# A change to a kernel

A Trainium2 kernel in raw Bass. Each change is traced through the code before it is run; then its result is given, and at the end why.

## The inputs

From the reference program:

~~~python
kernel_name = 'mk_adaln_ffn_d2_seqx_r4_bd91c2'
~~~

The reference program's inputs, by name, type and shape:

~~~text
x: float32 [128, 64, 1024]
cond_128: float32 [128, 128]
fside_S_0: float32 [64]
L0_cond_W0: float32 [128, 128]
L0_cond_b0: float32 [128]
L0_cond_W1: float32 [128, 128]
L0_cond_b1: float32 [128]
L0_cond_W2: float32 [128, 8]
L0_cond_b2: float32 [8]
L0_cond_weight: float32 [8, 64, 64, 1]
L0_cond_bias_k: float32 [8, 64]
L0_ffn_W_base: float32 [1024, 1024]
L0_ffn_b_base: float32 [1024]
L0_ffn_W_gate: float32 [8, 1024]
L0_ffn_W_thr: float32 [1, 1024]
L0_ffn_b_thr: float32 [1]
L0_ffn_A: float32 [8, 16, 1024]
L0_ffn_B: float32 [8, 1024, 16]
L1_cond_weight: float32 [64, 16, 9]
L1_cond_c_weight: float32 [64, 128]
L1_ffn_gate_w: float32 [8, 1024]
L1_ffn_base_w: float32 [1024, 1024]
L1_ffn_base_b: float32 [1024]
L1_ffn_lora_A: float32 [8, 16, 1024]
L1_ffn_lora_B: float32 [8, 1024, 16]
~~~

## The kernel

This version passes the check below. Parts that the changes do not touch are left out, as marked.

~~~python
import concourse.bass as bass
from concourse import mybir
from contextlib import ExitStack
F32 = mybir.dt.float32
F32R = mybir.dt.float32r
U32 = mybir.dt.uint32
ALU = mybir.AluOpType
ACT = mybir.ActivationFunctionType
AX = mybir.AxisListType
P = 128
C = 64
H = 1024
KT = H // P
HB = 512
# ... lines 15 to 17 left out
G, GC = 4, 16
TAPS, REACH = 9, 4
BR = 8
Q = H // BR
EIGHTHS = ((0, 3), (3, 6), (6, 8))
BANK0 = tuple(a * H // BR for a, _ in EIGHTHS)
UP_EIGHTHS = (0, 1, 2, 6, 3, 4, 5, 7)
BANKN = tuple((b - a) * H // BR for a, b in EIGHTHS)
NW = H + NAG[0]
BG = P // GC
SHIFT_ROWS = ((0, 112), (112, P - 1))
SHIFTS = 16 * len(SHIFT_ROWS)
STORE0 = 16 * (1 + BG)
# ... lines 31 to 37 stand in the diff
CH = H // NC
def bcast(ap, axis, n):
    v = ap.unsqueeze(axis)
    shape = list(v.shape)
    shape[axis] = n
    return v.broadcast_to(shape)
def build(nc, x, condw, condr, mixw, l0w, l0b, l0B, convw, l1w, l1b, l1B, out):
    NT = x.shape[0]
    STEPS = NT // P
    STORED0 = STORE0 * (STEPS // 2)
    x1 = nc.dram_tensor("x1_scratch", [NT, H], F32).ap()
    x1b = nc.dram_tensor("x1_block_scratch", [NT, H], F32).ap()
    rows = nc.dram_tensor("row_scratch", [2, STEPS, P], F32).ap()
    atts = nc.dram_tensor("att_scratch", [2, STEPS, MODES], F32).ap()
    with ExitStack() as ctx:
        def sb(name, shape, dt=F32):
            return ctx.enter_context(nc.sbuf_tensor(name, shape, dt))
        def sem(name):
            return ctx.enter_context(nc.semaphore(name))
        stage = sb("stage", [P, KT, NW])
        Whi, Wlo = sb("Whi", [P, KT, NW], F32R), sb("Wlo", [P, KT, NW], F32R)
        Bhi, Blo = sb("Bhi", [P, 2, H], F32R), sb("Blo", [P, 2, H], F32R)
        CT = sb("CT", [P, G, 2, 2, P], F32R)
        shifted = sb("shifted", [P, 2, HB])
        bias = sb("bias", [P, H])
        Xraw = sb("Xraw", [P, 2, H])
        Xhi, Xlo = sb("Xhi", [P, H], F32R), sb("Xlo", [P, H], F32R)
        Y = sb("Y", [P, H])
        Yhi, Ylo = sb("Yhi", [P, 2, H], F32R), sb("Ylo", [P, 2, H], F32R)
        res = sb("res", [P, 2, H])
        outb = sb("outb", [P, 2, H])
        row = sb("row", [P, 2, P])
        attb = sb("attb", [P, STEPS, MODES])
        mixbuf = sb("mixbuf", [P, 2, MODES * C])
        mixT, prod = (mixbuf[:, i, :].rearrange("p (k o) -> p k o", k=MODES) for i in range(2))
        side = mixbuf[:, :, :]
        agg = sb("agg", [P, C])
        M = sb("M", [P, 2, P], F32R)
# ... lines 76 to 78 left out
        ident = sb("ident", [P, P])
        iota = sb("iota", [P, E_])
        small = sb("small", [P, 64])
        idx = sb("idx", [P, E_], U32)
        nmax, den, rec = small[:, 0:1], small[:, 2:4], small[:, 4:6]
        texp, wsum, guard, rguard = small[:, 6:7], small[:, 7:8], small[:, 8:9], small[:, 9:10]
        nbthr, m8 = small[:, 10:11], small[:, 16:24]
        eg, adapted, wrelu, wts = small[:, 24:32], small[:, 32:40], small[:, 40:48], small[:, 48:56]
        diff, idxf, e2, s2, r2 = small[:, 1:2], small[:, 56:58], small[:, 58:59], small[:, 59:60], small[:, 60:61]
        hot2, hot12 = small[:, 24:32], small[:, 32:40]
# ... lines 89 to 94 stand in the diff
        conds = outb[:, 1, 0:condw.shape[1]]
# ... lines 96 to 108 stand in the diff
        craw = flat[:, H:H + G * 2 * P].rearrange("p (g w n) -> p g w n", g=G, w=2)
        b0raw = outb[:, 0, :]
        cond_in, condr_in, mix_in = sem("cond_in"), sem("condr_in"), sem("mix_in")
        b0_in, bias_in = sem("b0_in"), sem("bias_in")
        w_in = [sem(f"w_in{k}") for k in range(KT)]
# ... lines 114 to 119 stand in the diff
        base_tile = sem("base_tile")
        x_loaded = [sem(f"x_loaded{p}") for p in range(2)]
        g_loaded = [sem(f"g_loaded{p}") for p in range(2)]
        r_loaded = [sem(f"r_loaded{p}") for p in range(2)]
        row_loaded = [sem(f"row_loaded{p}") for p in range(2)]
        stored = [sem(f"stored{p}") for p in range(2)]
        side_zero, side_out, side_in, y_sum = sem("side_zero"), sem("side_out"), [sem(f"side_in{h}") for h in range(2)], sem("y_sum")
        x_hi, x_lo = sem("x_hi"), sem("x_lo")
        prod_ready, agg_ready, m_hi, m_lo = sem("prod_ready"), sem("agg_ready"), sem("m_hi"), sem("m_lo")
        mixed, y_part, y_chunk, yhi_half, ylo_half = sem("mixed"), sem("y_part"), sem("y_chunk"), sem("yhi_half"), sem("ylo_half")
        base_done, ag_copied = sem("base_done"), sem("ag_copied")
        nmax_ready, exp_ready, gate0 = sem("nmax_ready"), sem("exp_ready"), sem("gate0")
        m8_ready, diff_ready, exp2_ready, gate1 = sem("m8_ready"), sem("diff_ready"), sem("exp2_ready"), sem("gate1")
        hw_ready, tr_done, ht_hi, ht_lo = sem("hw_ready"), sem("tr_done"), sem("ht_hi"), sem("ht_lo")
        wts_ready, up_done = sem("wts_ready"), sem("up_done")
        res_ready, rest_added, o_done = sem("res_ready"), sem("rest_added"), sem("o_done")
        def as_f32(ap):
            return ap.bitcast(F32)
# ... lines 138 to 157 left out
        def _(sp):
            def load_x(j, par, layer):
                n = 2 * j + par
                if layer == 0:
                    sp.dma_start(Xraw[:, par, 0:H], x[bass.ds(n * P, P), :]).then_inc(x_loaded[par], 16)
                else:
                    sp.dma_start(Xraw[:, par, :], x1b[bass.ds((n - STEPS) * P, P), :]).then_inc(g_loaded[par], 16)
                sp.dma_start(row[:, par, :], rows[layer, bass.ds(n - layer * STEPS, 1), :].rearrange("a t -> (a t)")
                             .partition_broadcast(P)).then_inc(row_loaded[par], 16)
            sp.dma_start(conds, condw).then_inc(cond_in, 16)
            sp.dma_start(Xraw[:, 0, 0:H], x[0:P, :]).then_inc(x_loaded[0], 16)
# ... lines 169 to 192 stand in the diff
                n = 2 * j + par
                if lay2 is not None:
                    sp.wait_ge(x_hi, n + 1)
                    sp.wait_ge(x_lo, n + 1)
                    if lay == 0:
                        sp.wait_ge(res_ready, n + 1)
                    sp.wait_ge(y_chunk, NC * n + NC)
                    if lay2 == 1:
                        sp.wait_ge(stored[par], STORE0 * (j - STEPS // 2 + 2))
# ... lines 202 to 209 stand in the diff
                        to = craw[r * GC:(r + 1) * GC, :, :, :].rearrange("p g w (t o) -> p g w t o", o=GC)
                        t0, t1 = max(0, r - REACH), min(BR, r + REACH + 1)
                        u0 = t0 + REACH - r
                        sp.dma_start(to[:, :, 0, t0:t1, :], convw[:, :, u0:u0 + t1 - t0, :]).then_inc(conv_in, 16)
                        if r < REACH:
                            t0, t1, u0 = r + REACH, BR, 0
                        else:
                            t0, t1, u0 = 0, r - REACH + 1, BR + REACH - r
                        sp.dma_start(to[:, :, 1, t0:t1, :], convw[:, :, u0:u0 + t1 - t0, :]).then_inc(conv_in, 16)
                if isinstance(j, int) and n == STEPS - 1:
                    sp.dma_start(bias[:, :], l1b.partition_broadcast(P)).then_inc(bias_in, 16)
# ... lines 221 to 225 left out
                if isinstance(j, int) and n in (1, STEPS - 2):
                    if n > 1:
                        sp.wait_ge(s_hi, 3)
                        sp.wait_ge(s_loP, 2)
                    for k in range(0, KT // 2) if n == 1 else range(KT // 2, KT):
                        sp.dma_start(stage[:, k, 0:H + NAG[1]], l1w.rearrange("(p k) n -> p k n", p=P)[:, k, :])\
                            .then_inc(w_in[k], 16)
                if lay1 == 1:
                    sp.dma_start(res[:, 1 - par, :], x1[bass.ds((n + 1 - STEPS) * P, P), :])\
                        .then_inc(r_loaded[1 - par], 16)
            def shift(j, par, h):
                m = 2 * j + par - STEPS
                sp.wait_ge(side_out, NC * m + NC)
                if isinstance(m, int) and m == 0:
# ... lines 240 to 244 left out
            def store(j, par, layer):
# ... lines 246 to 248 left out
                sp.dma_start(to[bass.ds((n - layer * STEPS) * P, P), :], outb[:, par, :]).then_inc(stored[par], 16)
                if layer == 0:
                    blocks = x1b[bass.ds(n * P, P), :].rearrange("(r i) (b q) -> b i r q", r=BR, b=BG)
                    for b in range(BG):
                        sp.dma_start(blocks[b], outb[b * GC:(b + 1) * GC, par, :].rearrange("p (r q) -> p r q", r=BR))\
                            .then_inc(stored[par], 16)
            run(sp, step)
            store(STEPS - 1, 1, 1)
            for par in range(2):
# ... lines 258 to 263 stand in the diff
                               pattern=[[-1, P]], channel_multiplier=1).then_inc(consts, 1)
            for e in range(E_):
# ... lines 266 to 271 stand in the diff
                pool.wait_ge(w_hi, KT * layer + k + 1)
                w = H + NAG[layer]
                for i in range(PIECES):
                    piece = slice(i * w // PIECES, (i + 1) * w // PIECES)
                    last = pool.tensor_tensor(Wlo[:, k, piece], stage[:, k, piece], as_f32(Whi[:, k, piece]),
                                              ALU.subtract)
                last.then_inc(w_loP, 1)
            def low_x(j, par, layer):
                n = 2 * j + par
                w = H // PIECES
                pool.wait_ge(x_hi, n + 1)
                for i in range(PIECES):
                    piece = slice(i * w, (i + 1) * w)
# ... lines 285 to 294 stand in the diff
                n = 2 * j + par
                if layer == 0:
                    pool.wait_ge(x_loaded[par], 16 * (j + 1))
                    if not (isinstance(j, int) and j == 0):
                        pool.wait_ge(o_done, n - 1)
                    for i in range(PIECES):
                        r = slice(i * BR // PIECES, (i + 1) * BR // PIECES)
                        last = pool.tensor_tensor(res[:, par, :].rearrange("p (r q) -> p r q", r=BR)[:, r, :],
                                                  Xraw[:, par, 0:H].rearrange("p (q r) -> p r q", r=BR)[:, r, :],
                                                  bias[:, :].rearrange("p (r q) -> p r q", r=BR)[:, r, :], ALU.add)
                    last.then_inc(res_ready, 1)
                else:
                    if isinstance(j, int) and n == STEPS:
                        pool.wait_ge(bias_in, 32)
                    pool.wait_ge(r_loaded[par], 16 * (j - STEPS // 2 + 1))
                    for i in range(PIECES):
                        piece = slice(i * H // PIECES, (i + 1) * H // PIECES)
                        last = pool.tensor_tensor(res[:, par, piece], res[:, par, piece], bias[:, piece], ALU.add)
                    last.then_inc(res_ready, 1)
            residual(0, 0, 0)
            def step(j, par, lay0, lay, lay1, lay2):
# ... lines 316 to 323 stand in the diff
                        split_lo(k, 1)
                if lay2 is not None:
                    low_x(j + 1, par, lay2)
                if isinstance(j, int) and n == STEPS - 1:
                    for k in range(KT // 2 + 1, KT, 2):
                        split_lo(k, 1)
                if lay1 is not None:
                    residual(*after(j, par), lay1)
                if isinstance(j, int) and n == 1:
                    pool.wait_ge(s_hi, 2)
                    pool.tensor_tensor(Blo[:, 1, :], b1raw, as_f32(Bhi[:, 1, :]), ALU.subtract).then_inc(s_loP, 1)
                    pool.wait_ge(s_hi, 3)
                    pool.tensor_tensor(CT[:, :, 1, :, :], craw, as_f32(CT[:, :, 0, :, :]), ALU.subtract)\
                        .then_inc(s_loP, 1)
# ... lines 338 to 344 stand in the diff
                n = 2 * j + par
                if layer == 0:
                    act.wait_ge(x_loaded[par], 16 * (j + 1))
                else:
                    act.wait_ge(g_loaded[par], 16 * (j - STEPS // 2 + 1))
                if not (isinstance(n, int) and n == 0):
                    act.wait_ge(mixed, NC * n)
                nc.scalar.copy(Xhi[:, :], Xraw[:, par, :]).then_inc(x_hi, 1)
            def high_m(n):
                act.wait_ge(agg_ready, n + 1)
                nc.scalar.copy(M[0:C, 0, 0:C], agg[0:C, :])
                nc.scalar.copy(M[C:P, 0, C:P], agg[C:P, :]).then_inc(m_hi, 1)
            def split_y(j, par, layer, halves):
                n = 2 * j + par
                if 0 in halves and not (isinstance(j, int) and j == 0):
                    act.wait_ge(base_done, n - 1)
                for h in halves:
                    if layer == 0:
                        act.wait_ge(y_chunk, NC * n + 2 * h + 2)
                    else:
                        act.wait_ge(y_sum, 2 * (n - STEPS) + h + 1)
                    nc.scalar.copy(Yhi[:, par, h * HB:(h + 1) * HB], Y[:, h * HB:(h + 1) * HB])\
                        .then_inc(yhi_half, 1)
            def copy_side(j, par, chunks):
                m = 2 * j + par - STEPS
                for c in chunks:
                    act.wait_ge(y_chunk, NC * (m + STEPS) + c + 1)
                    if c == 0:
                        if isinstance(m, int) and m == 0:
                            act.wait_ge(agg_ready, STEPS)
# ... lines 375 to 379 left out
            def split_w(k, layer):
                act.wait_ge(w_in[k], 16 * (layer + 1))
                if layer:
                    if k < KT - 1:
                        act.wait_ge(base_tile, k + 1)
                    else:
# ... lines 386 to 396 stand in the diff
                                     accum_out=sum2[:, a:a + 1]).then_inc(act_cond, 1)
            act.wait_ge(consts, 3)
# ... lines 399 to 410 stand in the diff
            def step(j, par, lay0, lay, lay1, lay2):
                n = 2 * j + par
                last_of_0 = isinstance(j, int) and n == STEPS - 1
                if lay0 is not None:
                    weigh(*before(j, par), lay0)
                if lay1 == 0:
                    split_y(*after(j, par), 0, range(0, 1))
                    if lay2 is not None:
                        high_x(j + 1, par, lay2)
                    if lay0 is not None:
                        high_ht(*before(j, par))
                    split_y(*after(j, par), 0, range(1, 2))
                    if lay2 == 0:
                        high_m(n + 2)
                elif last_of_0:
                    split_w(0, 1)
                    split_w(1, 1)
                    copy_side(*after(j, par), range(0, 2))
                    split_w(2, 1)
                    copy_side(*after(j, par), range(2, NC))
                    split_w(3, 1)
                    high_ht(*before(j, par))
                    high_x(j + 1, par, lay2)
                    split_w(4, 1)
                    split_y(*after(j, par), 1, range(0, 1))
                    split_w(5, 1)
                    split_w(6, 1)
                    split_y(*after(j, par), 1, range(1, 2))
                    split_w(7, 1)
                elif lay1 == 1:
                    copy_side(*after(j, par), range(NC))
                    high_ht(*before(j, par))
                    if lay2 is not None:
                        high_x(j + 1, par, lay2)
                    split_y(*after(j, par), 1, range(2))
                else:
                    high_ht(*before(j, par))
                if isinstance(j, int) and n == 1:
                    act.wait_ge(l1s_in, 16)
                    nc.scalar.copy(Bhi[:, 1, :], b1raw).then_inc(s_hi, 1)
                    act.wait_ge(conv_in, 16 * 2 * BR)
                    nc.scalar.copy(CT[:, :, 0, :, :], craw).then_inc(s_hi, 1)
# ... lines 453 to 470 left out
        def _(dve):
            def mixing_matrix(n):
                nc.vector.tensor_tensor(prod, mixT, bcast(attv(n), 2, C), ALU.mult)\
                    .then_inc(prod_ready, 1)
                dve.wait_ge(prod_ready, n + 1)
                if not (isinstance(n, int) and n == 0):
                    dve.wait_ge(m_hi, n)
                nc.vector.tensor_reduce(agg[:, :], prod.rearrange("p k o -> p o k"), AX.X, ALU.add)\
                    .then_inc(agg_ready, 1)
            def low_m(n):
                dve.wait_ge(agg_ready, n + 1)
                dve.wait_ge(m_hi, n + 1)
                nc.vector.tensor_tensor(M[0:C, 1, 0:C], agg[0:C, :], as_f32(M[0:C, 0, 0:C]), ALU.subtract)
                nc.vector.tensor_tensor(M[C:P, 1, C:P], agg[C:P, :], as_f32(M[C:P, 0, C:P]), ALU.subtract)\
                    .then_inc(m_lo, 1)
            def attv(n):
                if isinstance(n, int):
                    return attb[:, n, :]
# ... lines 489 to 496 stand in the diff
                    if not (isinstance(n, int) and n == 0):
                        dve.wait_ge(yhi_half, 2 * n + (h - 1 if layer == 0 else 0))
                    if layer == 0:
                        bank = psT[:, c % 2, :].rearrange("p (b s n) -> p b s n", b=2, s=2)
                        y = Y[:, c * CH:(c + 1) * CH].rearrange("p (b n) -> p b n", b=2)
                        nc.vector.tensor_tensor(y, bank[:, :, 0, :], bcast(row[:, par, :], 1, 2), ALU.add).then_inc(y_part, 1)
                        dve.wait_ge(y_part, NC * n + c + 1)
                        nc.vector.tensor_tensor(y, bank[:, :, 1, :], y, ALU.add).then_inc(y_chunk, 1)
                    else:
                        bank = psT[:, c % 2, :].rearrange("p (b s t o) -> p b s t o", b=2, s=2, t=BR)
                        y = Y[:, :].rearrange("p (t b o) -> p b t o", t=BR, b=BG)[:, 2 * c:2 * c + 2]
                        add = bcast(row[:, par, c * 2 * GC:(c + 1) * 2 * GC].rearrange("p (b o) -> p b o", b=2), 2, BR)
                        nc.vector.tensor_tensor(y, bank[:, :, 0], add, ALU.add).then_inc(y_chunk, 1)
            def add_shifted(j, par, h):
                m = 2 * j + par - STEPS
                dve.wait_ge(side_in[h], SHIFTS * (m + 1))
                dve.wait_ge(y_chunk, NC * (m + STEPS) + NC)
                y = Y[:, h * HB:(h + 1) * HB]
                nc.vector.tensor_tensor(y, shifted[:, h, :], y, ALU.add).then_inc(y_sum, 1)
            def split_y(j, par, layer, halves):
                n = 2 * j + par
                for h in halves:
                    dve.wait_ge(yhi_half, 2 * n + h + 1)
                    nc.vector.tensor_tensor(Ylo[:, par, h * HB:(h + 1) * HB], Y[:, h * HB:(h + 1) * HB],
                                            as_f32(Yhi[:, par, h * HB:(h + 1) * HB]), ALU.subtract)\
                        .then_inc(ylo_half, 1)
            def split_w(k, layer):
                dve.wait_ge(w_hi, KT * layer + k + 1)
                w = H + NAG[layer]
                nc.vector.tensor_tensor(Wlo[:, k, 0:w], stage[:, k, 0:w], as_f32(Whi[:, k, 0:w]), ALU.subtract)\
                    .then_inc(w_lo, 1)
            def add_rest(j, par):
                n = 2 * j + par
                r0, r1 = EIGHTHS[2]
                rest = res[:, par, r0 * Q:r1 * Q]
                dve.wait_ge(res_ready, n + 1)
                nc.vector.tensor_tensor(rest, psB[:, 3 * par + 2, 0:BANKN[2]], rest, ALU.add).then_inc(rest_added, 1)
            def emit(j, par, layer):
# ... lines 535 to 537 left out
                if not (isinstance(j, int) and j == 0):
                    dve.wait_ge(stored[par], STORE0 * j if layer == 0 else STORED0 + 16 * (j - STEPS // 2))
                to = outb[:, par, :].rearrange("p (r q) -> p r q" if layer == 0 else "p (q r) -> p r q", r=BR)
                for b, (r0, r1) in enumerate(EIGHTHS):
                    if b < 2:
                        product = psB[:, 3 * par + b, 0:BANKN[b]].rearrange("p (r q) -> p r q", q=Q)
                    else:
                        product = psB[:, 3 * par:3 * par + 2, BANKN[0]:HB]
                    last = nc.vector.tensor_tensor(
                        to[:, r0:r1, :], product,
                        res[:, par, :].rearrange("p (r q) -> p r q", r=BR)[:, r0:r1, :], ALU.add)
                last.then_inc(o_done, 1)
            dve.wait_ge(condr_in, 16)
            dve.wait_ge(mm_cond, 4)
            nc.vector.tensor_tensor(lg, psG[0:STEPS, 128:144].rearrange("p (a k) -> p a k", a=2),
# ... lines 553 to 588 stand in the diff
                nc.vector.tensor_reduce(nmax, logits, AX.X, ALU.max, negate=True).then_inc(nmax_ready, 1)
                dve.wait_ge(exp_ready, n + 1)
                nc.vector.tensor_scalar(den[:, 1:2], texp, 1.0, 8.0, ALU.add, ALU.mult).then_inc(gate0, 1)
                dve.wait_ge(gate0, g + 1)
                nc.vector.reciprocal(rec, den).then_inc(gate0, 1)
                dve.wait_ge(gate0, g + 2)
                nc.vector.tensor_scalar(adapted, eg, rec[:, 0:1], rec[:, 1:2], ALU.mult, ALU.subtract)\
                    .then_inc(gate0, 1)
                dve.wait_ge(gate0, g + 3)
                nc.vector.tensor_scalar(wrelu, adapted, 0.0, 0.0, ALU.max, ALU.add, accum_out=wsum).then_inc(gate0, 1)
                dve.wait_ge(gate0, g + 4)
                nc.vector.scalar_tensor_tensor(guard, wsum, 0.0, wsum, ALU.is_equal, ALU.add).then_inc(gate0, 1)
                dve.wait_ge(gate0, g + 5)
                nc.vector.reciprocal(rguard, guard).then_inc(gate0, 1)
                dve.wait_ge(gate0, g + 6)
                return nc.vector.tensor_scalar(wts, wrelu, rguard, 2.0, ALU.mult, ALU.mult)
            def gates1(j, par, logits):
# ... lines 606 to 609 left out
                nc.vector.tensor_tensor(diff, m8[:, 1:2], m8[:, 0:1], ALU.subtract).then_inc(diff_ready, 1)
# ... lines 611 to 614 left out
                nc.vector.tensor_scalar(s2, e2, 1.0, None, ALU.add).then_inc(gate1, 1)
                dve.wait_ge(gate1, g + 3)
                nc.vector.reciprocal(r2, s2).then_inc(gate1, 1)
                nc.vector.tensor_scalar(hot2, iota[:, :], idxf[:, 1:2], e2, ALU.is_equal, ALU.mult).then_inc(gate1, 1)
                dve.wait_ge(gate1, g + 5)
                nc.vector.scalar_tensor_tensor(hot12, iota[:, :], idxf[:, 0:1], hot2, ALU.is_equal, ALU.add)\
                    .then_inc(gate1, 1)
                dve.wait_ge(gate1, g + 6)
                return nc.vector.tensor_scalar(wts, hot12, r2, 2.0, ALU.mult, ALU.mult)
            def weigh(j, par, layer):
                n = 2 * j + par
                w = NAG[layer]
                bank = psB[:, 3 * par + 2, BANKN[2]:BANKN[2] + w]
# ... lines 628 to 632 left out
                if not (isinstance(n, int) and n == 0):
                    dve.wait_ge(tr_done, n)
                nc.vector.tensor_tensor(hw[:, :].rearrange("p (e r) -> p e r", e=E_),
                                        ag[:, 0:ER].rearrange("p (e r) -> p e r", e=E_),
                                        bcast(wts, 2, R_), ALU.mult).then_inc(hw_ready, 1)
            def low_ht(j, par):
                n = 2 * j + par
                dve.wait_ge(ht_hi, n + 1)
                nc.vector.tensor_tensor(HTlo[:, :], turned(par), as_f32(HThi[:, :]), ALU.subtract).then_inc(ht_lo, 1)
            def step(j, par, lay0, lay, lay1, lay2):
                n = 2 * j + par
# ... lines 644 to 649 stand in the diff
                        mixing_matrix(n + 2)
                    evacuate_y(*after(j, par), 0, range(2, 3))
                    split_y(*after(j, par), 0, range(0, 1))
                    evacuate_y(*after(j, par), 0, range(3, NC))
                    if lay0 is not None:
                        low_ht(*before(j, par))
                        add_rest(*before(j, par))
                    split_y(*after(j, par), 0, range(1, 2))
                    if lay2 == 0:
                        low_m(n + 2)
                    if lay0 is not None:
                        emit(*before(j, par), lay0)
                elif last_of_0:
                    evacuate_y(*after(j, par), 1, range(NC))
                    split_w(0, 1)
                    split_w(2, 1)
# ... lines 666 to 668 left out
                    split_y(*after(j, par), 1, range(0, 1))
                    emit(*before(j, par), lay0)
                    add_shifted(*after(j, par), 1)
                    split_y(*after(j, par), 1, range(1, 2))
                elif lay1 == 1:
                    evacuate_y(*after(j, par), 1, range(0, 2))
                    if isinstance(j, int) and n == STEPS:
                        split_w(4, 1)
                    evacuate_y(*after(j, par), 1, range(2, NC))
                    if isinstance(j, int) and n == STEPS:
                        split_w(6, 1)
# ... lines 680 to 683 left out
                    split_y(*after(j, par), 1, range(0, 1))
                    add_shifted(*after(j, par), 1)
                    split_y(*after(j, par), 1, range(1, 2))
# ... lines 687 to 696 left out
        def _(pe):
            mm = nc.tensor.matmul
            def mix(j, par, layer, c):
                n = 2 * j + par
                if c == 0:
# ... lines 702 to 706 left out
                    elif isinstance(j, int) and n == STEPS:
                        pe.wait_ge(s_hi, 3)
                        pe.wait_ge(s_loP, 2)
                if layer == 1 and not (isinstance(j, int) and n == STEPS and c < 2):
                    pe.wait_ge(side_out, NC * (n - STEPS) + c - 1)
                elif not (isinstance(n, int) and n == 0 and c < 2):
                    pe.wait_ge(y_chunk, NC * n + c - 1)
                for t in range(2):
# ... lines 715 to 717 left out
                    if layer == 0:
                        mm(to, Xhi[:, xs], M[:, :, :].rearrange("p s n -> p (s n)"), start=True, stop=False)
                        last = mm(to[:, 0:P], Xlo[:, xs], M[:, 0, :], start=False, stop=True)
                    else:
                        hi, lo = (CT[:, k % G, s, :, :].rearrange("p w n -> p (w n)") for s in range(2))
                        mm(to, Xhi[:, xs], hi, start=True, stop=False)
                        mm(to, Xhi[:, xs], lo, start=False, stop=False)
                        last = mm(to, Xlo[:, xs], hi, start=False, stop=True)
                last.then_inc(mixed, 1)
            def base(j, par, layer, k):
                n = 2 * j + par
                if k % (KT // 2) == 0:
                    pe.wait_ge(yhi_half, 2 * n + 1 + 2 * k // KT)
                    pe.wait_ge(ylo_half, 2 * n + 1 + 2 * k // KT)
                if k == 0 and not (isinstance(j, int) and j == 0):
# ... lines 733 to 739 stand in the diff
                        cols = BANKN[b] + (NAG[layer] if b == 2 else 0)
                        last = mm(psB[:, 3 * par + b, 0:cols], y, w[:, k, BANK0[b]:BANK0[b] + cols],
                                  start=(k == 0 and y is yh and w is Whi), stop=(k == KT - 1 and y is yl))
                if isinstance(j, int) and n == STEPS - 1 and k < KT - 1:
                    last.then_inc(base_tile, 1)
                if k == KT - 1:
                    last.then_inc(base_done, 1)
            def turn(j, par):
                n = 2 * j + par
                pe.wait_ge(hw_ready, n + 1)
                if isinstance(n, int) and n == 0:
                    pe.wait_ge(consts, 1)
                mm(turned(par), hw[:, :], ident[:, :], start=True, stop=True, is_transpose=True).then_inc(tr_done, 1)
            def up(j, par, layer):
                n = 2 * j + par
                if isinstance(n, int) and n == 0:
                    pe.wait_ge(s_hi, 1)
                    pe.wait_ge(s_lo, 1)
                pe.wait_ge(ht_hi, n + 1)
                pe.wait_ge(ht_lo, n + 1)
                for y, w in ((HThi, Bhi), (HThi, Blo), (HTlo, Bhi)):
                    for b in range(2):
                        last = mm(psB[:, 3 * par + b, :], y[:, :], w[:, layer, b * HB:(b + 1) * HB],
                                  start=False, stop=(y is HTlo), skip_group_check=True)
                last.then_inc(up_done, 1)
            pe.wait_ge(cond_in, 16)
            mm(psG[:, 0:P], w0s, emb, start=True, stop=True).then_inc(mm_cond, 1)
            for a in range(2):
                last = mm(psT[0:STEPS, 0, a * C:(a + 1) * C], emb[:, a * STEPS:(a + 1) * STEPS], cws,
                          start=True, stop=True)
            last.then_inc(mm_cond, 1)
            pe.wait_ge(act_cond, 1)
            mm(psW[:, 0:P], w1s, h0, start=True, stop=True).then_inc(mm_cond, 1)
            pe.wait_ge(act_cond, 2)
            for a in range(2):
# ... lines 775 to 782 stand in the diff
                first = isinstance(j, int) and j == 0 and par == 0
                mix_after = MIX_AFTER_FIRST if first else CONV_AFTER if lay1 == 1 else MIX_AFTER
                for k in range(KT):
                    base(j, par, lay, k)
                    if k == TURN_AFTER[lay] and lay0 is not None:
                        turn(*before(j, par))
                    for c in range(NC):
# ... lines 790 to 797 left out
def kernel(**inputs):
# ... lines 799 to 802 left out
    def rq(w):
        return w.reshape(*w.shape[:-1], Q, BR).swapaxes(-1, -2).reshape(w.shape)
    def up(w):
        return rq(w).reshape(ER, BR, Q)[:, UP_EIGHTHS, :].reshape(ER, H)
    arrays = {
        "x": a["x"].reshape(-1, H),
# ... lines 809 to 811 left out
        "condr": np.concatenate([a["L0_cond_bias_k"].reshape(-1), a["L0_cond_b2"], a["fside_S_0"], a["L0_ffn_b_thr"]]),
        "mixw": a["L0_cond_weight"][..., 0].transpose(2, 0, 1),
        "l0w": np.concatenate([rq(a["L0_ffn_W_base"].T), a["L0_ffn_A"].reshape(ER, H).T, a["L0_ffn_W_gate"].T,
                               a["L0_ffn_W_thr"].T], axis=1),
        "l0b": rq(a["L0_ffn_b_base"]),
        "l0B": up(a["L0_ffn_B"].transpose(0, 2, 1).reshape(ER, H)),
        "convw": a["L1_cond_weight"].reshape(G, GC, GC, TAPS)[..., ::-1].transpose(2, 0, 3, 1),
        "l1w": np.concatenate([rq(a["L1_ffn_base_w"].T), a["L1_ffn_lora_A"].reshape(ER, H).T,
                               a["L1_ffn_gate_w"].T], axis=1),
        "l1b": rq(a["L1_ffn_base_b"]),
        "l1B": up(a["L1_ffn_lora_B"].transpose(0, 2, 1).reshape(ER, H)),
# ... lines 823 to 825 left out
    for name, v in arrays.items():
        v = np.ascontiguousarray(v)
        feeds[f"in_{name}"] = v
        args.append(nc.dram_tensor(f"in_{name}", v.shape, mybir.dt.from_np(v.dtype), kind="ExternalInput").ap())
    out = nc.dram_tensor("out", (a["x"].shape[0] * C, H), F32, kind="ExternalOutput").ap()
# ... lines 831 to 833 left out
~~~

## The check

Each version is built for the chip and then run in the instruction-level simulator with its race detector on. The run must end, and the outputs must be finite and agree with the reference within bounds. A version can fail by a data race, a semaphore race, a deadlock, NaN or inf, wrong values, a read of memory that it has not written, or a refusal by the build. The simulator fills memory that was never written with NaN and refuses most reads of bytes that still belong to an earlier tile.

## Change 1, to the kernel above

~~~diff
--- before.py
+++ after.py
@@ -31,7 +31,9 @@
 MODES = 8
 MIX_AFTER = (0, 1, 2, 3)
 CONV_AFTER = (0, 1, 2, 2)
-MIX_AFTER_FIRST = (1, 3, 4, 5)
+MIX_AFTER_FIRST = (3, 4, 5, 6)
+LOW_W = ((2, 3, 4, 5), (0, 2, 4, 6))
+LOW_W_POOL = ((0, 1, 6, 7), (1, 3, 5, 7))
 TURN_AFTER, UP_AFTER = (4, 2), (5, 3)
 PIECES = 4
 NC = 4
@@ -89,6 +91,8 @@
         psB = ctx.enter_context(nc.psum_tensor("psB", [P, 6, HB], F32))
         psT = ctx.enter_context(nc.psum_tensor("psT", [P, 2, HB], F32))
         psG, psW = psB[:, 0, :], psB[:, 1, :]
+        att0_bank, att_turned_bank = psB[:, 3, 0:MODES], psB[0:2 * MODES, 4, 0:STEPS]
+        arow_bank, row0_bank = psB[0:STEPS, 5, 0:P], psB[:, 2, 0:P]
         def turned(par):
             return psB[:, 3 * par + 2, BANKN[2]:BANKN[2] + P]
         h0, h1 = Y[:, 0:P], Y[:, P:2 * P]
@@ -96,13 +100,16 @@
         w0s, emb, w1s = (conds[:, k * P:(k + 1) * P] for k in range(3))
         w2s, cws = conds[:, 3 * P:3 * P + MODES], conds[:, 3 * P + MODES:3 * P + MODES + C]
         b0s, b1s = conds[:, 456:457], conds[:, 457:458]
-        condrs = Y[:, 2 * P:2 * P + condr.shape[0]]
-        mixbs = condrs[0:STEPS, 0:MODES * C].rearrange("p (k o) -> p k o", k=MODES)
-        b2s, cbs = condrs[0:STEPS, 512:520], condrs[0:STEPS, 520:584]
-        bthrs = condrs[:, 584:585]
+        condrs = Y[:, 2 * P:2 * P + condr.shape[0] - MODES * C]
+        b2s, cbs = condrs[0:STEPS, 0:8], condrs[0:STEPS, 8:72]
+        bthrs = condrs[:, 72:73]
         lg, ex, att = (Y[0:STEPS, k:k + 16].rearrange("p (a k) -> p a k", a=2) for k in (900, 916, 932))
         nmx2, sum2, rec2 = Y[0:STEPS, 948:950], Y[0:STEPS, 950:952], Y[0:STEPS, 952:954]
-        aprod = outb[0:STEPS, 0, :].rearrange("p (a k o) -> p a k o", a=2, k=MODES)
+        att_flat = Y[0:STEPS, 932:948]
+        half_ones = res[0:1, 1, 0:2 * P].rearrange("p (a n) -> p a n", a=2)
+        one_row = res[0:1, 1, 2 * P:3 * P]
+        bias_diag = res[0:2 * MODES, 1, 3 * P:4 * P]
+        att_turned = res[0:2 * MODES, 1, 4 * P:4 * P + STEPS]
         arow, crow = outb[0:STEPS, 1, 768:896], outb[0:STEPS, 1, 896:1024]
         flat = stage[:, KT - 2:KT, :].rearrange("p k n -> p (k n)")
         b1raw = flat[:, 0:H]
@@ -114,6 +121,7 @@
         l1s_in, conv_zero, conv_in = sem("l1s_in"), sem("conv_zero"), sem("conv_in")
         ident_zero, consts = sem("ident_zero"), sem("consts")
         mm_cond, act_cond, dve_cond = sem("mm_cond"), sem("act_cond"), sem("dve_cond")
+        diag_zero, diag_in, row0_ready = sem("diag_zero"), sem("diag_in"), sem("row0_ready")
         cond_out, att_in = sem("cond_out"), sem("att_in")
         w_hi, w_lo, w_loP = sem("w_hi"), sem("w_lo"), sem("w_loP")
         s_hi, s_lo, s_loP = sem("s_hi"), sem("s_lo"), sem("s_loP")
@@ -169,24 +177,22 @@
             def load_w(ks):
                 for k in ks:
                     sp.dma_start(stage[:, k, 0:NW - 1], l0w[k * P:(k + 1) * P, :]).then_inc(w_in[k], 16)
-            load_w(range(0, 1))
-            sp.wait_ge(dve_cond, 4)
+            load_w(range(0, 4))
+            sp.wait_ge(dve_cond, 6)
             sp.dma_start(atts.rearrange("a s k -> s a k"), att).then_inc(cond_out, 16)
-            load_w(range(1, 2))
+            sp.dma_start(Xraw[:, 1, 0:H], x[P:2 * P, :]).then_inc(x_loaded[1], 16)
             sp.wait_ge(cond_out, 16)
             for a in range(2):
                 sp.dma_start(attb[a * C:(a + 1) * C, :, :].rearrange("p s k -> p (s k)"),
                              atts[a].rearrange("s k -> (s k)").partition_broadcast(C)).then_inc(att_in, 16)
-            sp.wait_ge(dve_cond, 6)
+            load_w(range(4, 5))
+            sp.wait_ge(dve_cond, 8)
             sp.dma_start(rows[0], arow).then_inc(cond_out, 16)
             sp.dma_start(rows[1], crow).then_inc(cond_out, 16)
-            load_w(range(2, 3))
+            load_w(range(5, 6))
             sp.wait_ge(cond_out, 48)
-            for par in range(2):
-                sp.dma_start(row[:, par, :], rows[0, par, :].partition_broadcast(P)).then_inc(row_loaded[par], 16)
-            load_w(range(3, 5))
-            sp.dma_start(Xraw[:, 1, 0:H], x[P:2 * P, :]).then_inc(x_loaded[1], 16)
-            load_w(range(5, KT))
+            sp.dma_start(row[:, 1, :], rows[0, 1, :].partition_broadcast(P)).then_inc(row_loaded[1], 16)
+            load_w(range(6, KT))
             sp.dma_start(b0raw, l0B).then_inc(b0_in, 16)
             sp.dma_start(bias[:, :], l0b.partition_broadcast(P)).then_inc(bias_in, 16)
             def step(j, par, lay0, lay, lay1, lay2):
@@ -202,8 +208,8 @@
                     load_x(j + 1, par, lay2)
                 if lay == 0 and isinstance(j, int) and n == 0:
                     sp.wait_ge(w_hi, KT)
-                    sp.wait_ge(w_lo, KT // 2)
-                    sp.wait_ge(w_loP, KT // 2)
+                    sp.wait_ge(w_lo, len(LOW_W[0]))
+                    sp.wait_ge(w_loP, len(LOW_W_POOL[0]))
                     sp.dma_start(b1raw, l1B).then_inc(l1s_in, 16)
                     sp.wait_ge(conv_zero, 1)
                     for r in range(BR):
@@ -258,6 +264,7 @@
                 sp.wait_ge(stored[par], STORED0 + 16 * (STEPS // 2))
         @block.gpsimd
         def _(pool):
+            pool.memset(bias_diag, 0.0).then_inc(diag_zero, 1)
             pool.memset(ident[:, :], 0.0).then_inc(ident_zero, 1)
             pool.wait_ge(ident_zero, 1)
             pool.affine_select(out=ident[:, :], in_=ident[:, :], compare_op=ALU.not_equal, fill=1.0, base=0,
@@ -266,6 +273,10 @@
                 last = pool.memset(iota[:, e:e + 1], float(e))
             last.then_inc(consts, 1)
             pool.memset(as_f32(M[:, :, :]), 0.0)
+            pool.memset(one_row, 1.0)
+            for a in range(2):
+                for b in range(2):
+                    pool.memset(half_ones[:, a, b * C:(b + 1) * C], 1.0 if a == b else 0.0)
             pool.memset(stage[:, :, NW - 1:NW], 0.0).then_inc(consts, 1)
             pool.memset(shifted[:, :, :], 0.0).then_inc(side_zero, 1)
             def split_lo(k, layer):
@@ -285,10 +296,10 @@
                     last = pool.tensor_tensor(Xlo[:, piece], Xraw[:, par, piece], as_f32(Xhi[:, piece]), ALU.subtract)
                 last.then_inc(x_lo, 1)
             low_x(0, 0, 0)
-            for k in range(1, KT // 2, 2):
+            for k in LOW_W_POOL[0][:2]:
                 split_lo(k, 0)
             low_x(0, 1, 0)
-            for k in range(KT // 2 + 1, KT, 2):
+            for k in LOW_W_POOL[0][2:]:
                 split_lo(k, 0)
             pool.wait_ge(bias_in, 16)
             def residual(j, par, layer):
@@ -316,8 +327,9 @@
                 n = 2 * j + par
                 if isinstance(j, int) and n == 0:
                     pool.wait_ge(w_hi, KT)
-                    pool.wait_ge(w_lo, KT // 2)
-                    pool.wait_ge(w_loP, KT // 2)
+                    pool.wait_ge(w_lo, len(LOW_W[0]))
+                    pool.wait_ge(w_loP, len(LOW_W_POOL[0]))
+                    pool.wait_ge(mm_cond, 8)
                     pool.memset(craw, 0.0).then_inc(conv_zero, 1)
                 if isinstance(j, int) and n == STEPS - 1:
                     for k in range(1, KT // 2, 2):
@@ -338,7 +350,11 @@
             run(pool, step)
         @block.scalar
         def _(act):
-            act.dma_start(condrs, condr.partition_broadcast(P)).then_inc(condr_in, 16)
+            act.dma_start(condrs, condr[MODES * C:].partition_broadcast(P)).then_inc(condr_in, 16)
+            act.wait_ge(diag_zero, 1)
+            for a in range(2):
+                act.dma_start(bias_diag[a * MODES:(a + 1) * MODES, a * C:(a + 1) * C],
+                              condr[0:MODES * C].rearrange("(k o) -> k o", k=MODES)).then_inc(diag_in, 16)
             for a in range(2):
                 act.dma_start(mixT[a * C:(a + 1) * C, :, :], mixw).then_inc(mix_in, 16)
             def high_x(j, par, layer):
@@ -386,11 +402,11 @@
                         act.wait_ge(base_done, STEPS)
                 w = H + NAG[layer]
                 nc.scalar.copy(Whi[:, k, 0:w], stage[:, k, 0:w]).then_inc(w_hi, 1)
+            high_x(0, 0, 0)
             act.wait_ge(mm_cond, 1)
             nc.scalar.activation(h0, psG[:, 0:P], ACT.Gelu, bias=b0s).then_inc(act_cond, 1)
             act.wait_ge(mm_cond, 3)
             nc.scalar.activation(h1, psW[:, 0:P], ACT.Gelu, bias=b1s).then_inc(act_cond, 1)
-            high_x(0, 0, 0)
             act.wait_ge(dve_cond, 2)
             for a in range(2):
                 nc.scalar.activation(ex[:, a, :], lg[:, a, :], ACT.Exp, bias=nmx2[:, a:a + 1],
@@ -399,12 +415,14 @@
             for k in range(2):
                 split_w(k, 0)
             high_m(0)
-            for k in range(2, KT // 2):
+            for k in range(2, 3):
                 split_w(k, 0)
             split_y(0, 0, 0, range(2))
             high_x(0, 1, 0)
+            for k in range(3, 5):
+                split_w(k, 0)
             high_m(1)
-            for k in range(KT // 2, KT):
+            for k in range(5, KT):
                 split_w(k, 0)
             act.wait_ge(b0_in, 16)
             nc.scalar.copy(Bhi[:, 0, :], b0raw).then_inc(s_hi, 1)
@@ -489,8 +507,10 @@
                 return attb[:, bass.ds(n, 1), :].rearrange("p a k -> p (a k)")
             def evacuate_y(j, par, layer, chunks):
                 n = 2 * j + par
-                if 0 in chunks:
-                    dve.wait_ge(row_loaded[par], 16 * (j + 1))
+                if 0 in chunks and isinstance(n, int) and n == 0:
+                    dve.wait_ge(row0_ready, 1)
+                elif 0 in chunks:
+                    dve.wait_ge(row_loaded[par], 16 * (j + par))
                 for c in chunks:
                     h = c // 2
                     dve.wait_ge(mixed, NC * n + c + 1)
@@ -553,36 +573,37 @@
                                     bcast(b2s[:, 0:E_], 1, 2), ALU.add).then_inc(dve_cond, 1)
             dve.wait_ge(dve_cond, 1)
             nc.vector.tensor_reduce(nmx2, lg, AX.X, ALU.max, negate=True).then_inc(dve_cond, 1)
-            dve.wait_ge(act_cond, 4)
-            nc.vector.reciprocal(rec2, sum2).then_inc(dve_cond, 1)
-            dve.wait_ge(dve_cond, 3)
-            nc.vector.tensor_tensor(att, ex, bcast(rec2, 2, MODES), ALU.mult).then_inc(dve_cond, 1)
-            dve.wait_ge(dve_cond, 4)
-            for a in range(2):
-                last = nc.vector.tensor_tensor(aprod[:, a], mixbs, bcast(att[:, a, :], 2, C), ALU.mult)
-            last.then_inc(dve_cond, 1)
-            dve.wait_ge(dve_cond, 5)
-            for a in range(2):
-                nc.vector.tensor_reduce(arow[:, a * C:(a + 1) * C], aprod[:, a].rearrange("p k o -> p o k"),
-                                        AX.X, ALU.add)
             nc.vector.tensor_tensor(crow.rearrange("p (a o) -> p a o", a=2),
                                     psT[0:STEPS, 0, 0:P].rearrange("p (a o) -> p a o", a=2),
                                     bcast(cbs, 1, 2), ALU.add).then_inc(dve_cond, 1)
             nc.vector.tensor_scalar(nbthr, bthrs, -1.0, None, ALU.mult).then_inc(dve_cond, 1)
+            dve.wait_ge(act_cond, 4)
+            nc.vector.reciprocal(rec2, sum2).then_inc(dve_cond, 1)
+            dve.wait_ge(dve_cond, 5)
+            nc.vector.tensor_tensor(att, ex, bcast(rec2, 2, MODES), ALU.mult).then_inc(dve_cond, 1)
+            dve.wait_ge(mix_in, 32)
+            dve.wait_ge(mm_cond, 5)
+            nc.vector.tensor_tensor(prod, mixT, bcast(att0_bank, 2, C), ALU.mult).then_inc(prod_ready, 1)
+            dve.wait_ge(mm_cond, 6)
+            nc.vector.tensor_copy(att_turned, att_turned_bank).then_inc(dve_cond, 1)
+            dve.wait_ge(prod_ready, 1)
+            nc.vector.tensor_reduce(agg[:, :], prod.rearrange("p k o -> p o k"), AX.X, ALU.add).then_inc(agg_ready, 1)
+            dve.wait_ge(mm_cond, 7)
+            nc.vector.tensor_copy(arow, arow_bank).then_inc(dve_cond, 1)
+            low_m(0)
+            dve.wait_ge(mm_cond, 8)
+            nc.vector.tensor_copy(row[:, 0, :], row0_bank).then_inc(row0_ready, 1)
+            evacuate_y(0, 0, 0, range(3))
+            split_y(0, 0, 0, range(1))
+            evacuate_y(0, 0, 0, range(3, NC))
+            split_w(2, 0)
+            split_y(0, 0, 0, range(1, 2))
             dve.wait_ge(att_in, 32)
-            dve.wait_ge(mix_in, 32)
-            mixing_matrix(0)
-            low_m(0)
-            split_w(0, 0)
-            evacuate_y(0, 0, 0, range(NC))
-            split_y(0, 0, 0, range(2))
             mixing_matrix(1)
-            split_w(2, 0)
+            split_w(3, 0)
             low_m(1)
-            for k in range(KT // 2, KT, 2):
+            for k in range(4, 6):
                 split_w(k, 0)
-            dve.wait_ge(s_hi, 1)
-            nc.vector.tensor_tensor(Blo[:, 0, :], b0raw, as_f32(Bhi[:, 0, :]), ALU.subtract).then_inc(s_lo, 1)
             def gates0(j, par, logits):
                 n = 2 * j + par
                 g = 6 * n
@@ -644,6 +665,9 @@
                 last_of_0 = isinstance(j, int) and n == STEPS - 1
                 if lay0 is not None:
                     weigh(*before(j, par), lay0)
+                if isinstance(j, int) and n == 1:
+                    dve.wait_ge(s_hi, 1)
+                    nc.vector.tensor_tensor(Blo[:, 0, :], b0raw, as_f32(Bhi[:, 0, :]), ALU.subtract).then_inc(s_lo, 1)
                 if lay1 == 0:
                     evacuate_y(*after(j, par), 0, range(0, 2))
                     if lay2 == 0:
@@ -733,7 +757,8 @@
                     pe.wait_ge(o_done, n - 1)
                 if isinstance(j, int) and n in (0, STEPS):
                     pe.wait_ge(w_hi, KT * layer + k + 1)
-                    pe.wait_ge(w_loP if k % 2 else w_lo, KT // 2 * layer + k // 2 + 1)
+                    sem, order = (w_lo, LOW_W) if k in LOW_W[layer] else (w_loP, LOW_W_POOL)
+                    pe.wait_ge(sem, KT // 2 * layer + order[layer].index(k) + 1)
                 yh, yl = Yhi[:, par, k * P:(k + 1) * P], Ylo[:, par, k * P:(k + 1) * P]
                 for y, w in ((yh, Whi), (yh, Wlo), (yl, Whi)):
                     for b in range(3):
@@ -775,8 +800,17 @@
                 last = mm(psG[0:STEPS, 128 + a * E_:128 + (a + 1) * E_], h1[:, a * STEPS:(a + 1) * STEPS], w2s,
                           start=True, stop=True)
             last.then_inc(mm_cond, 1)
+            pe.wait_ge(consts, 3)
             pe.wait_ge(dve_cond, 6)
-            pe.wait_ge(consts, 3)
+            for a in range(2):
+                last = mm(att0_bank, half_ones[:, a, :], att[0:1, a, :], start=(a == 0), stop=(a == 1))
+            last.then_inc(mm_cond, 1)
+            mm(att_turned_bank, att_flat, ident[0:STEPS, 0:STEPS], start=True, stop=True).then_inc(mm_cond, 1)
+            pe.wait_ge(diag_in, 32)
+            pe.wait_ge(dve_cond, 7)
+            mm(arow_bank, att_turned, bias_diag, start=True, stop=True).then_inc(mm_cond, 1)
+            pe.wait_ge(dve_cond, 8)
+            mm(row0_bank, one_row, arow[0:1, :], start=True, stop=True).then_inc(mm_cond, 1)
             for c in range(NC):
                 mix(0, 0, 0, c)
             def step(j, par, lay0, lay, lay1, lay2):
~~~

### Trace

1. Hunks in order.
 - Constants: `MIX_AFTER_FIRST` becomes (3,4,5,6); `LOW_W` and `LOW_W_POOL` are new.
 - PSUM names: att0 in bank 3, turned att in bank 4, arow in bank 5, row0 in bank 2.
 - SBUF names: `condrs` shrinks to Y 256..329; `half_ones`, `one_row`, `bias_diag`, `att_turned` lie in `res[:,1]`, columns 0..512+STEPS.
 - Semaphores `diag_zero`, `diag_in`, `row0_ready` are new.
 - SP: loads reordered, `dve_cond` thresholds 6 and 8, the par 0 row load dropped.
 - Pool: memsets, split order, a `mm_cond` 8 wait.
 - ACT: diagonal DMAs, earlier `high_x(0,0,0)`, reordered splits.
 - DVE: new row wait, the prologue rewritten, `att_in` wait moved down, `Blo` moved to step n=1.
 - PE: `base` waits by index, four new products before the first mix.

2. Do the `dve_cond` numbers still match? DVE increments: lg 1, nmx2 2, crow 3, nbthr 4, rec2 5, att 6, att_turned 7, arow 8. ACT's wait for 2 covers nmx2. SP's 6 covers att, and its 8 covers arow and crow. PE's 6, 7 and 8 cover att, att_turned and arow. All match.

3. `mm_cond`: w0 1, cws 2, w1 3, w2 4, att0 5, turned 6, arow 7, row0 8. DVE waits 5, 6, 7 and 8 before the matching reads. Each needs an earlier PE product; the `dve_cond` counts that PE waits for are raised earlier on DVE, and `consts` and `diag_in` wait on none of these, so there is no cycle.

4. Are the products right? att0: for a=0 and a=1, `half_ones[:,a,:]` is [1,128] and `att[0:1,a,:]` is [1,8]; partition p gets att[0, p//64, :], the layout `attb` has. Turned: [STEPS,16] against `ident[0:STEPS,0:STEPS]` gives [16,STEPS]. arow: [16,STEPS] against [16,128] sums over k within each half. row0: a row of ones broadcasts `arow[0:1]`. The values agree with the old arithmetic.

5. Who writes the operands first? `bias_diag` is zeroed, `diag_zero` rises, ACT waits for it and issues two DMAs, and PE waits `diag_in` 32, the full count of both. `half_ones` and `one_row` are written by Pool before the memset that raises `consts` to 3; PE waits `consts` 3. Pool's residual for n=1 overwrites `res[:,1]` only after `pool.wait_ge(mm_cond, 8)`. This region is closed.

6. PSUM banks: `base(0,0)` writes banks 0 to 2 and could meet the row0 read in bank 2. It waits `yhi_half` and `ylo_half`, both of which follow `evacuate_y`, which waits `row0_ready`. Banks 3, 4 and 5 are read by DVE before the par 1 work. While DVE reads bank 3, PE writes bank 4, another bank. crow reads psT before `dve_cond` 6, which PE awaits before its mixes.

7. Row counts: the first row load on par 0 is now the one for n=2, so the wait for (1,0) is 16*(1+0)=16; for (0,1) it is 16*(0+1)=16; for (1,1) it is 32. These match.

8. `base` waits: on layer 0, k=0 uses w_loP ≥1, k=1 w_loP ≥2, k=2..5 w_lo ≥1..4, k=6,7 w_loP ≥3,4. Pool splits 0,1 then 6,7; DVE splits 2,3,4,5. On layer 1 the even and odd lists give the old values 4+k//2+1. Closed. The local name `sem` in `base` shadows nothing used there.

9. Does moving `Blo` starve PE? The first `up` comes in step 1, after `weigh` in step 1; DVE makes Blo right after that `weigh`. `emit(0,0)`, which overwrites b0raw in `outb[:,0]`, is later on DVE, behind its wait for `up_done` 1, and the `up` that raises it waits `s_hi` 1 and `s_lo` 1. Closed.

10. The removed order: before, DVE ran `dve.wait_ge(att_in, 32)` ahead of every `evacuate_y`. That wait also meant SP had passed `sp.wait_ge(cond_out, 16)`, hence the DMA `atts... , att` had finished reading Y. Now `evacuate_y(0, 0, 0, range(3))` and `evacuate_y(0, 0, 0, range(3, NC))` come before it.

11. Which bytes overlap? `att` is Y[0:STEPS, 932:948]. CH = 1024/4 = 256, so chunk 3 writes Y[:, 768:1024], on all partitions. The store of att reads exactly inside it. The h0/h1 columns (0..256) were last read for `mm_cond` 4, and condrs (256..329) only by DVE, whose wait for `dve_cond` 5 covers those reads, so chunks 0 and 1 are harmless.

12. Could another chain order the DMA's read before chunk 3's write? Chunk 3 waits `mixed` 4 and `y_part` 4. `mixed` 4 needs PE's mix c=3, with `y_chunk` 2. PE's earlier waits are `consts`, `dve_cond`, `diag_in`, plus the mix c=0 waits (lines left out, which by their producers concern Xhi, Xlo and M). M comes from `agg`, now made from `att0_bank`, not from `attb`.

13. ACT before `high_m(0)` does split_w(0) and (1); before `split_y` it does split_w(2). These need w_in[0..2], and `load_w(range(0, 4))` is issued before the att store. DVE's `split_y` of half 0, between the two evacuations, needs only `yhi_half` 1, from that same ACT stretch. Pool's `low_x(0,0,0)` needs `x_hi` 1. SP's first actions after `cond_out` 16 raise att_in, w_in[4], `cond_out` again for the rows stores, w_in[5] and row_loaded[1]; none is awaited before chunk 3. ACT reaches split_w(4) only after `split_y(0,0,0,range(2))`, which itself needs `y_chunk` 4, that is, after chunk 3.

14. Does `dve_cond` 6 help? It orders att's write before the store's issue, not the store's read before a later write. The Trainium skill's DMA page says only the full completion increment shows that a transfer is over; no such wait stands between. The row0 detour via `dve_cond` 8 waits on nothing that depends on `cond_out`. So the DMA's read of Y and the chunk 3 write are unordered.

15. The other stores: arow and crow sit in outb[:,1,768:]. Par 1's emit comes after `row_loaded[1]`, which is issued after `cond_out` 48. These remain ordered, unlike att.

16. Weighing: no deadlock, wrong operand or missing writer showed in the printed lines. The one fault is the write-after-read on Y columns 932..947 between SP's att store and DVE's chunk 3 evacuation. In time the store would usually finish earlier, so values would likely be right, but nothing orders the pair, and a race detector should report it. The forecast is a data race.

Verdict before the run: it fails with a data race (chance of passing: 10 in 100).

### Result

The version failed with a data race.

~~~text
RaceCondition: Single-core race (core 0)
WRITE(Y) without proper synchronization with prior op READ(Y) that updates cond_out to 16, but this WRITE only waited on cond_out >= 0. The prior op is SDMA packets on HWDGE queue of SP (qSPDynamicHW) engines 0,1,2,3,4,5,6,7,8,9,10,11,12,13,14,15 (#6 on engine 0).
Prior Instruction I-59 :  SP DMACopy wait:S[dve_cond]>=6 out=[dt.float32@att_scratch_set:[[8, 64], [512, 2], [1, 8]]] in=[dt.float32@Y_set+932:[[1024, 64], [8, 2], [1, 8]]] queue=qSPDynamicHW mode=Copy oob_is_err=True cce_op=AluOpType.bypass single_packet=False ant_dge_precooked=False  update:S[cond_out]+=16
Current Instruction I-1193 : DVE TensorTensor wait:S[mixed]>=4 out=[dt.float32@Y_set+768:[[1024, 128], [1, 256]]] in=[dt.float32@psT_set+512:[[1024, 128], [256, 2], [1, 128]], dt.float32@row_set:[[256, 128], [0, 2], [1, 128]]] op=AluOpType.add  update:S[y_part]++1
~~~

## Trying a fix

Steps 10 to 14 found it. READ(Y) at 932 is SP's `att` store, I-59; the write at 768 over 256 columns, `mixed` 4, is chunk 3. The message has that write waiting for `cond_out` 0, against the store's completion count of 16.

~~~diff
--- before.py
+++ after.py
@@ -596,4 +596,5 @@
             evacuate_y(0, 0, 0, range(3))
             split_y(0, 0, 0, range(1))
+            dve.wait_ge(cond_out, 16)
             evacuate_y(0, 0, 0, range(3, NC))
             split_w(2, 0)
~~~

The wait for 16 counts the whole store before chunk 3 writes Y. SP issues the two row stores only after its own wait for 16, so their later increments are ordered after the counted ones. The store needs only `dve_cond` 6, raised earlier on DVE, so no cycle appears. The row stores' reads of `outb` stay ordered through `row_loaded[1]`. What remains is a fault this race hid, perhaps one resting on left-out lines. Chance of passing: 87 in 100.

The patched version passed the check.

The run confirms that `dve.wait_ge(cond_out, 16)` before chunk 3 ends the race and brings no deadlock or wrong value in the simulator; the patched version was not run on a chip. It cures the fault with no more order than the shared bytes need. It gives up the overlap of the `att` store with chunk 3, with what stands behind it in DVE's queue and with what waits for chunk 3 on other engines; chunks 0 to 2 and the early mixing matrix stay ahead of `att_in`. The printed lines show no other place to mend.

## Why change 1 failed

Before the change, `dve.wait_ge(att_in, 32)` stood ahead of `evacuate_y`. SP issues the `att_in` loads only after `sp.wait_ge(cond_out, 16)`, so that wait protected Y as well. The deciding rule is on the Trainium skill's DMA page: only the full completion increment shows a transfer is over. A chip is exposed too: a late read would send Y values into `att_scratch`, which feeds later mixing matrices. How often is not run.

The trace in hindsight. Steps 10 to 14 decided it, and they hold. Step 12 rested partly on left-out mix waits, inferred from their producers; the failing run's message settles that doubt, since the write was reached with nothing known of `cond_out`. Step 12's list of PE's earlier waits leaves out `cond_in` and `act_cond`; neither depends on `cond_out`, so its conclusion stands. Step 16's "values would likely be right" is a guess and not run. The patched version's pass agrees with step 16 that this was the one fault the check could show.

To carry over. When a wait is moved or bypassed because its data now comes another way, list what else it implied, in particular that a DMA store had finished reading a scratch region that a later write reuses.
